# A change to a kernel

A Trainium2 kernel in Tile. Each change is traced through the code before it is run; then its result is given, and at the end why.

## The inputs

The reference program's inputs, by name, type and shape:

~~~text
x: float32 [3125, 256]
src: int32 [103125]
dst: int32 [103125]
edge_attr_64: float32 [103125, 64]
L0_gnn_W_message: float32 [320, 256]
L0_gnn_mlp_W0: float32 [256, 256]
L0_gnn_mlp_b0: float32 [256]
L0_gnn_mlp_W1: float32 [256, 256]
L0_gnn_mlp_b1: float32 [256]
L0_gnn_mlp_W2: float32 [256, 256]
L0_gnn_mlp_b2: float32 [256]
L0_gnn_ln_aggr_scale: float32 [256]
L0_gnn_ln_aggr_bias: float32 [256]
L0_gnn_ln_out_scale: float32 [256]
L0_gnn_ln_out_bias: float32 [256]
L0_mix_Wq: float32 [4, 256, 256]
L0_mix_Wk: float32 [4, 256, 256]
L0_mix_Wv: float32 [4, 256, 256]
L0_mix_Wo: float32 [4, 256, 256]
L0_mix_bo: float32 [4, 256]
L0_mix_ln1_g: float32 [4, 256]
L0_mix_ln1_b: float32 [4, 256]
L0_mix_W1: float32 [4, 256, 1024]
L0_mix_b1: float32 [4, 1024]
L0_mix_W2: float32 [4, 1024, 256]
L0_mix_b2: float32 [4, 256]
L0_mix_ln2_g: float32 [4, 256]
L0_mix_ln2_b: float32 [4, 256]
L0_ffn_W_gat: float32 [256, 16]
L0_ffn_att_src: float32 [4, 4]
L0_ffn_att_dst: float32 [4, 4]
L0_ffn_b_gat: float32 [16]
L0_ffn_ln_gamma: float32 [16]
L0_ffn_ln_beta: float32 [16]
L0_ffn_W1: float32 [4, 256, 512]
L0_ffn_b1: float32 [4, 512]
L0_ffn_W2: float32 [4, 512, 256]
L0_ffn_b2: float32 [4, 256]
L0_ffn_edge_index: int32 [2, 65536]
~~~

## The kernel

This version passes the check below. Parts that the changes do not touch are left out, as marked.

~~~python
from contextlib import ExitStack
import concourse.bass as bass
import concourse.tile as tile
from concourse import mybir
from concourse.masks import make_identity
from concourse._compat import with_exitstack
F32 = mybir.dt.float32
BF16 = mybir.dt.bfloat16
I32 = mybir.dt.int32
F16 = mybir.dt.float16
AF = mybir.ActivationFunctionType
ALU = mybir.AluOpType
AX = mybir.AxisListType
PSUM = bass.MemoryType.PSUM
DRAM = bass.MemoryType.DRAM
P = 128
N = 3125
NT = 25
NP = NT * P
LAST = N - (NT - 1) * P
D = 256
DE = 64
DM = D + DE
E = 103125
KB = 4
EB = KB * P
TM = -(-E // P)
EP = TM * P
NB = -(-EP // EB)
KM = 8
NACC = 3
AR = 26 * P
DEPTH = 4
FF = 1024
HEADS = 8
DH = D // HEADS
E2 = 65536
TE = E2 // P
NEXP = 4
GC = 8
SRC = 4096
LO = 32
H4 = 4
HG = 16
ROW = 24
FEW = 400
NONE = NT * P - 1
FF2 = 512
BIG = 1.0e30
PAIRS = [list(range(c, min(c + 2, NT))) for c in range(0, NT, 2)]
CHUNKS = [list(range(c, min(c + 4, NT))) for c in range(0, NT, 4)]
@with_exitstack
def kernel_body(ctx: ExitStack, tc: tile.TileContext, a: dict, out: bass.AP):
    nc = tc.nc
    ctx.enter_context(nc.allow_non_contiguous_dma(reason="short vectors by partition"))
    V, S, G, T = nc.vector, nc.scalar, nc.gpsimd, nc.tensor
    const = ctx.enter_context(tc.tile_pool(name="const", bufs=1))
    state = ctx.enter_context(tc.tile_pool(name="state", bufs=1))
    small = ctx.enter_context(tc.tile_pool(name="small", bufs=4))
    dram = ctx.enter_context(tc.tile_pool(name="dram", bufs=1, space=DRAM))
    pg = ctx.enter_context(tc.tile_pool(name="pg", bufs=2, space=PSUM))
    pa = ctx.enter_context(tc.tile_pool(name="pa", bufs=3, space=PSUM))
    pt = ctx.enter_context(tc.tile_pool(name="pt", bufs=2, space=PSUM))
    px = ctx.enter_context(tc.tile_pool(name="px", bufs=1, space=PSUM))
    ident = const.tile([P, P], F32, name="ident")
    make_identity(nc, ident)
    ones = const.tile([P, P], F32, name="ones")
    V.memset(ones, 1.0)
    before = const.tile([P, P], F32, name="before")
    G.affine_select(out=before, in_=ones, pattern=[[1, P]], compare_op=ALU.is_gt, fill=0.0,
                    base=0, channel_multiplier=-1)
    after = const.tile([P, P], F32, name="after")
    G.affine_select(out=after, in_=ones, pattern=[[-1, P]], compare_op=ALU.is_gt, fill=0.0,
                    base=0, channel_multiplier=1)
    blocks = const.tile([P, P], F32, name="blocks")
# ... lines 76 to 78 left out
    ones_b = const.tile([65, P], BF16, name="ones_b")
    V.memset(ones_b, 1.0)
    eps5 = const.tile([P, 1], F32, name="eps5")
    V.memset(eps5, 1e-5)
    eps6 = const.tile([P, 1], F32, name="eps6")
    V.memset(eps6, 1e-6)
    spare = const.tile([P, 1], F32, name="spare")
    G.iota(spare, pattern=[[0, 1]], base=N, channel_multiplier=1, allow_small_or_imprecise_dtypes=True)
    ids = const.tile([P, P], F32, name="ids")
    G.iota(ids, pattern=[[1, P]], base=0, channel_multiplier=0, allow_small_or_imprecise_dtypes=True)
    zero = const.tile([P, DE * H4], F32, name="zero")
    V.memset(zero, 0.0)
    def rows(ap, t):
        return ap[t * P:(t + 1) * P, :]
    def stats(src, mv):
        st = small.tile([P, 6], F32, name="bst")
        V.bn_stats(st, src)
        V.bn_aggr(mv, st)
    def rstd_of(mv, eps, r=None):
        k = mv.shape[1]
        r = small.tile([P, 2, 9], F32, name="rstd") if r is None else r
        y = r[:, 0, :k]
        S.activation(y, mv[:, :, 1], AF.Sqrt, bias=eps)
        V.reciprocal(y, y)
        V.scalar_tensor_tensor(r[:, 1, :k], mv[:, :, 0], -1.0, y, op0=ALU.mult, op1=ALU.mult)
        return r
    def normed(dst, src, r, i):
        S.activation(dst, src, AF.Identity, bias=r[:, 1, i:i + 1], scale=r[:, 0, i:i + 1])
    def by_row(pool, vec, n, name):
        t = pool.tile([P, n], F32, name=name)
        nc.sync.dma_start(t, vec.rearrange("(o n) -> o n", o=1).to_broadcast([P, n]))
        return t
    def by_column(pool, vec, c, name):
        t = pool.tile([P, c], F32, name=name)
        nc.sync.dma_start(t, vec.rearrange("(c p) -> p c", p=P))
        return t
    def weight(pool, w, c, n, name):
        t = pool.tile([P, c, n], F32, name=name)
        nc.sync.dma_start(t, w.rearrange("(c p) n -> p c n", p=P))
        return t
    def bias_rows(pool, vec, name, **k):
        full = pool.tile([65, D], F32, name=f"{name}_full", **k)
        nc.sync.dma_start(full, vec.rearrange("(o n) -> o n", o=1).to_broadcast([65, D]))
        parts = pool.tile([65, 2, D], BF16, name=f"{name}_parts", **k)
        part = pool.tile([65, D], BF16, name=f"{name}_part", **k)
# ... lines 124 to 131 left out
    def transposed(dst, tiles, scale=None, bias=None):
        for c in range(2):
            ps = pt.tile([P, 512], F32, name="ps_t")
            for i, src in enumerate(tiles):
                T.transpose(ps[:, i * P:(i + 1) * P], src[:, c * P:(c + 1) * P], ident)
            w = len(tiles) * P
            if scale is None:
                S.copy(dst[:, c, :], ps[:, :w])
            else:
                S.activation(dst[:, c, :], ps[:, :w], AF.Identity, bias=bias[:, c:c + 1], scale=scale[:, c:c + 1])
    xm = state.tile([P, NT, D], F32, name="xm")
    xn_d = dram.tile([NP, D], F32, name="xn_d")
    mv = state.tile([P, NT, 2], F32, name="mv")
    V.memset(xm[:, NT - 1, :], 0.0)
    for c in CHUNKS[:-1]:
        nc.sync.dma_start(xm[:, c[0]:c[-1] + 1, :],
                          a["x"][c[0] * P:(c[-1] + 1) * P, :].rearrange("(c p) d -> p c d", p=P))
    nc.sync.dma_start(xm[:LAST, NT - 1, :], a["x"][(NT - 1) * P:N, :])
    for c in CHUNKS:
        for t in c:
            stats(xm[:, t, :], mv[:, t, :])
        r = rstd_of(mv[:, c[0]:c[-1] + 1, :], eps5)
        for i, t in enumerate(c):
            normed(xm[:, t, :], xm[:, t, :], r, i)
        nc.sync.dma_start(xn_d[c[0] * P:(c[-1] + 1) * P, :].rearrange("(c p) d -> p c d", p=P),
                          xm[:, c[0]:c[-1] + 1, :])
    hT = state.tile([P, 2, NP], F32, name="hT")
    tab = state.tile([P, NT, ROW + 1], F32, name="tab")
    tab_d = dram.tile([NP, ROW], F32, name="tab_d")
    gx_d = dram.tile([NP, D], F32, name="gx_d")
    early = ExitStack()
    so = ctx.enter_context(tc.tile_pool(name="so", bufs=1))
    mx = early.enter_context(tc.tile_pool(name="mx", bufs=1))
    mw = early.enter_context(tc.tile_pool(name="mw", bufs=3))
    mi_open = ExitStack()
    mi = mi_open.enter_context(tc.tile_pool(name="mi", bufs=1))
    run_d = dram.tile([EP + NP, DM], F32, name="run_d")
    nc.sync.dma_start(run_d[EP:, :].rearrange("(p k) c -> p (k c)", p=P).rearrange("p (k c) -> p k c", c=250),
                      zero[:, :250].rearrange("p (o c) -> p o c", o=1).to_broadcast([P, NT * DM // 250, 250]))
    dst_p = a["dst"][:EP].rearrange("(p t) -> p t", t=TM)
    src_i = mi.tile([P, TM], I32, name="src_i")
    nc.sync.dma_start(src_i, a["src"][:EP].rearrange("(p t) -> p t", t=TM))
    dst_h = mi.tile([P, TM], F16, name="dst_h")
    dx = ExitStack()
    dstx = dx.enter_context(tc.tile_pool(name="dx", bufs=1)).tile([P, TM + 1], I32, name="dstx")
    V.memset(dstx[:, 0:1], -1)
    nc.sync.dma_start(dstx[:, 1:], dst_p)
    nc.sync.dma_start(dstx[1:P, 0:1], dst_p[0:P - 1, TM - 1:TM])
    nxt = mi.tile([P, 1], I32, name="nxt")
    V.memset(nxt, -1)
    nc.sync.dma_start(nxt[0:P - 1, :], dst_p[1:P, 0:1])
    stay = mi.tile([P, TM], BF16, name="stay")
    falls = small.tile([P, 1], F32, name="falls")
    V.tensor_tensor(stay, dstx[:, 1:], dstx[:, :TM], op=ALU.is_lt)
    V.tensor_reduce(falls, stay, AX.X, ALU.max)
    V.tensor_tensor(stay, dstx[:, 1:], dstx[:, :TM], op=ALU.is_equal)
    V.tensor_scalar(dst_h, dstx[:, 1:], float(-SRC // 2), None, op0=ALU.add)
    lastd = state.tile([P, 1], F32, name="lastd")
    V.tensor_copy(lastd, dstx[:, TM:])
    prevd = state.tile([P, 1], F32, name="prevd")
    V.tensor_copy(prevd, dstx[:, 0:1])
    never = const.tile([P, 1], F32, name="never")
# ... lines 194 to 196 left out
    cont = state.tile([P, 1], F32, name="cont")
    V.tensor_tensor(cont, dstx[:, TM:], nxt, op=ALU.is_equal)
    dx.close()
    ps = pg.tile([P, DM], F32, name="ps_g")
    T.matmul(ps[:, :1], ones, falls, start=True, stop=True)
    unsorted = state.tile([P, 1], F32, name="unsorted")
    V.tensor_scalar(unsorted, ps[:, :1], 1.0, None, op0=ALU.min)
    in_order = small.tile([P, 1], F32, name="in_order")
    V.tensor_scalar(in_order, unsorted, -1.0, 1.0, op0=ALU.mult, op1=ALU.add)
    V.tensor_tensor(cont, cont, in_order, op=ALU.mult)
    uns_i = state.tile([P, 1], I32, name="uns_i")
    V.tensor_copy(uns_i, unsorted)
    def message_batch(gb, acc, b):
        e0 = b * EB
        ne = min(EB, E - e0)
        row = gb.tile([P, EB], I32, name="g_row")
        nc.sync.dma_start(row, a["dst"][e0:e0 + EB].rearrange("(o n) -> o n", o=1).to_broadcast([P, EB]))
        si = gb.tile([P, KB], I32, name="g_src", bufs=3)
        nc.sync.dma_start(si, a["src"][e0:e0 + EB].rearrange("(p t) -> p t", t=KB))
        di = gb.tile([P, KB], I32, name="g_dst", bufs=3)
        nc.sync.dma_start(di, a["dst"][e0:e0 + EB].rearrange("(p t) -> p t", t=KB))
        m = gb.tile([P, KB, DM], F32, name="g_m", bufs=2)
        if ne < EB:
            V.memset(m[:, :, D:], 0.0)
        full, rest = divmod(ne, KB)
        src = a["edge_attr_64"][e0:e0 + full * KB, :].rearrange("(p t) d -> p t d", t=KB)
        nc.sync.dma_start(m[:full, :, D:], src)
        if rest:
            nc.sync.dma_start(m[full:full + 1, :rest, D:],
                              a["edge_attr_64"][e0 + full * KB:e0 + ne, :].rearrange("(o t) d -> o t d", o=1))
        for t in range(KB):
            G.indirect_dma_start(out=m[:, t, :D], out_offset=None, in_=xn_d,
                                 in_offset=bass.IndirectOffsetOnAxis(ap=si[:, t:t + 1], axis=0))
        same = gb.tile([P, KB, P], F32, name="g_same")
        V.tensor_tensor(same, row.rearrange("p (j t) -> p t j", t=KB),
                        di.rearrange("p (t o) -> p t o", o=1).to_broadcast([P, KB, P]), op=ALU.is_equal)
        seen = gb.tile([P, KB, P], BF16, name="g_seen", bufs=1)
        V.tensor_tensor(seen, same, after.rearrange("p (o j) -> p o j", o=1).to_broadcast([P, KB, P]), op=ALU.mult)
        n_seen = small.tile([P, KB], F32, name="n_seen")
        V.tensor_reduce(n_seen, seen, AX.X, ALU.max)
        away = small.tile([P, KB], F32, name="away")
        V.tensor_scalar(away, di, -1.0, spare, op0=ALU.mult, op1=ALU.add)
        V.tensor_tensor(away, away, n_seen, op=ALU.mult)
        to = gb.tile([P, KB], I32, name="g_to", bufs=3)
        V.tensor_tensor(to, di, away, op=ALU.add)
        for t in range(KB):
            ps = pg.tile([P, DM], F32, name="ps_g")
            T.matmul(ps, same[:, t, :], m[:, t, :], start=True, stop=True)
            o = gb.tile([P, DM], F32, name="g_o", bufs=6)
            S.copy(o, ps)
            G.indirect_dma_start(out=acc[(b * KB + t) % NACC],
                                 out_offset=bass.IndirectOffsetOnAxis(ap=to[:, t:t + 1], axis=0),
                                 in_=o, in_offset=None, compute_op=ALU.add)
    flag = nc.values_load(uns_i[0:1, 0:1], min_val=0, max_val=1)
    with tc.If(flag > 0):
        acc = [dram.tile([AR, DM], F32, name=f"acc{r}") for r in range(NACC)]
        with tc.tile_pool(name="gb", bufs=2) as gb:
            none = gb.tile([P, DM], F32, name="g_o", bufs=6)
            V.memset(none, 0.0)
            for r in range(NACC):
                nc.sync.dma_start(acc[r].rearrange("(p k) c -> p k c", p=P),
                                  none.rearrange("p (o c) -> p o c", o=1).to_broadcast([P, AR // P, DM]))
            for b in range(NB):
                message_batch(gb, acc, b)
            for t in range(NT):
                part = []
                for r in range(NACC):
                    m = gb.tile([P, DM], F32, name="g_part", tag="g_o", bufs=6)
                    nc.sync.dma_start(m, rows(acc[r], t))
                    part.append(m)
                for r in range(1, NACC):
                    V.tensor_tensor(part[0], part[0], part[r], op=ALU.add)
                nc.sync.dma_start(run_d[EP + t * P:EP + (t + 1) * P, :], part[0])
    pairs0 = so.tile([P, TE], I32, name="pairs0", tag="pairs")
    lo = so.tile([P, TE], F16, name="lo")
    hi = so.tile([P, TE], F16, name="hi")
    row_h = dram.tile([TE // GC, GC * P], F16, name="row_h")
    with tc.tile_pool(name="tmp", bufs=1) as tmp:
        e, e_src = (tmp.tile([P, TE], I32, name=f"e_{k}") for k in range(2))
        for k, x in enumerate((e, e_src)):
            nc.sync.dma_start(x, a["L0_ffn_edge_index"][1 - k, :].rearrange("(p t) -> p t", t=TE))
        d = tmp.tile([P, TE], I32, name="digit")
        V.tensor_single_scalar(d, e, 5, op=ALU.logical_shift_right)
        V.tensor_copy(hi, d)
        hi_f = tmp.tile([P, TE], F32, name="hi_f")
        V.tensor_copy(hi_f, d)
        ps = pt.tile([P, 512], F32, name="ps_t")
        for k in range(TE // P):
            T.transpose(ps[:, k * P:(k + 1) * P], hi_f[:, k * P:(k + 1) * P], ident)
        rows_t = so.tile([P, TE], F16, name="rows_t", tag="oh_hi", bufs=2)
        S.copy(rows_t, ps)
        nc.sync.dma_start(row_h.rearrange("(k a) (b e) -> (a b) k e", a=P // GC, e=P),
                          rows_t.rearrange("t (k e) -> t k e", e=P))
        V.tensor_single_scalar(d, e, LO - 1, op=ALU.bitwise_and)
        V.tensor_copy(lo, d)
        V.tensor_scalar(pairs0, e_src, float(N - 1), None, op0=ALU.min)
    bins = const.tile([P, P, GC], F16, name="bins")
    G.iota(bins, pattern=[[1, P], [0, GC]], base=0, channel_multiplier=0, allow_small_or_imprecise_dtypes=True)
    bin_p = const.tile([P, 1], F32, name="bin_p")
    G.iota(bin_p, pattern=[[0, 1]], base=0, channel_multiplier=1, allow_small_or_imprecise_dtypes=True)
    ident_h = const.tile([P, P], F16, name="ident_h")
    V.tensor_copy(ident_h, ident)
    mask = const.tile([P, P], F16, name="mask")
    V.tensor_scalar(mask, before, -1.0, None, op0=ALU.add)
    ones_h = const.tile([P, 1], F16, name="ones_h")
    V.memset(ones_h, 1.0)
    goes = const.tile([P, LO, GC + 1], F16, name="goes")
    V.memset(goes, 1.0)
    V.memset(goes[:, :, 0], 0.0)
    half = const.tile([P, 1], F32, name="half")
    V.memset(half, -E2 / 2)
    last_t = state.tile([P, NT], F32, name="last_t")
    has_m = state.tile([P, NT], F32, name="has_m")
    sum_i = state.tile([P, NT], I32, name="sum_i")
    def etile(name, dt=F32, shape=(P, NT)):
        return mi.tile(list(shape), dt, name=name)
    node_n, prev_t, whole_t, above = (etile(n) for n in ("node_n", "prev_t", "whole_t", "above"))
    cnt2n = etile("cnt2n", shape=(P, 2, NT))
    sums_ps = px.tile([P, LO + 2 * NT], F32, name="sums_ps")
    table, whole_ps, first_ps = sums_ps[:, :LO], sums_ps[:, LO:LO + NT], sums_ps[:, LO + NT:]
    def ends_begin():
        offs = etile("offs")
        G.iota(node_n, pattern=[[P, NT]], base=0, channel_multiplier=1, allow_small_or_imprecise_dtypes=True)
        G.iota(offs, pattern=[[P, NT]], base=0, channel_multiplier=0, allow_small_or_imprecise_dtypes=True)
        V.tensor_scalar(last_t, offs, -1.0, lastd, op0=ALU.mult, op1=ALU.add)
        V.tensor_scalar(prev_t, offs, -1.0, prevd, op0=ALU.mult, op1=ALU.add)
        V.tensor_scalar(whole_t, last_t, never, None, op0=ALU.max)
        V.tensor_scalar(above, node_n, -1.0, SRC // 2 - 0.5, op0=ALU.mult, op1=ALU.add)
    def ends_tile(t):
        buf = so.tile([P, 8 * P], F16, name="ends_buf", tag="hr", bufs=2)
# ... lines 327 to 333 left out
        for k, (c0, c1) in enumerate(((0, TM // 2), (TM // 2, TM))):
            ps = pa.tile([P, 512], F32, name="ps_a")
# ... lines 336 to 339 left out
    d0_f = small.tile([P, 1], F32, name="d0_f", bufs=1)
    f0 = state.tile([P, 2], F32, name="f0")
    d0 = state.tile([P, 1], I32, name="d0")
    first_t = state.tile([P, NT], F32, name="first_t")
    def ends_sum():
# ... lines 345 to 353 left out
        V.scalar_tensor_tensor(cnt, whole_ps, float(TM), cnt, op0=ALU.mult, op1=ALU.add)
        cnt_d = dram.tile([1 + NP, 1], F32, name="cnt_d")
# ... lines 356 to 358 left out
    def ends_done():
        V.tensor_tensor(has_m, cnt, own_n, op=ALU.is_gt)
        V.tensor_scalar(has_m, has_m, unsorted, None, op0=ALU.max)
        V.tensor_scalar(cnt, cnt, -1.0, 0.0, op0=ALU.add, op1=ALU.max)
        V.tensor_scalar(node_n, node_n, float(EP), None, op0=ALU.add)
        V.tensor_tensor(node_n, node_n, cnt, op=ALU.subtract)
        V.scalar_tensor_tensor(cnt, node_n, unsorted, cnt, op0=ALU.mult, op1=ALU.add)
        V.tensor_copy(sum_i, cnt)
    msgs = ExitStack()
    mg = msgs.enter_context(tc.tile_pool(name="mg", bufs=1))
    last_m = state.tile([P, DM], F32, name="last_m")
# ... lines 370 to 379 left out
        src = attr[:full * TM, :].rearrange("(p t) d -> p t d", t=TM)[:, t0:t0 + k, :]
        for p0, p1 in ((0, 112), (112, full)):
# ... lines 382 to 386 left out
    STARTS = list(range(0, TM, KM))
    chunks = []
    def gather_chunk():
        t0 = STARTS[len(chunks)]
        k = min(KM, TM - t0)
        m = mg.tile([P, KM, DM], F32, name="m_run", bufs=3)
        attributes(m, t0, k)
        for t in range(k):
            last_gather[0] = G.indirect_dma_start(
                out=m[:, t, :D], out_offset=None, in_=xn_d,
                in_offset=bass.IndirectOffsetOnAxis(ap=src_i[:, t0 + t:t0 + t + 1], axis=0))
        chunks.append(m)
# ... lines 399 to 417 left out
    FIRST, COLUMN, PIECE = 46.0, 1.38, 0.9
    clock = {"now": 58.0, "columns": 0, "sent": 0}
    pieces = []
    def piece():
        if next(pieces[0], True):
            pieces.pop(0)
        clock["now"] += PIECE
# ... lines 425 to 442 left out
    def message_nodes():
        mi_open.close()
        pw = early.enter_context(tc.tile_pool(name="pw", bufs=1))
        wk2 = early.enter_context(tc.tile_pool(name="wk2", bufs=1))
        wm = pw.tile([P, 3, D], F32, name="wm")
# ... lines 448 to 456 left out
        def fetch(c):
            agg = wk2.tile([P, 2, DM], F32, name="aggr", bufs=3)
            for i, t in enumerate(c):
                last_gather[0] = G.indirect_dma_start(
                    out=agg[:, i, :], out_offset=None, in_=run_d,
                    in_offset=bass.IndirectOffsetOnAxis(ap=sum_i[:, t:t + 1], axis=0))
            fetched[c[0]] = agg
        def pair(c):
            agg = fetched[c[0]]
            k, n0, w = len(c), c[0] * P, len(c) * P
            for i, t in enumerate(c):
                goes_on = wk2.tile([P, P], F32, name="goes_on")
                V.tensor_scalar(goes_on, ids, last_t[:, t:t + 1], cont, op0=ALU.is_equal, op1=ALU.mult)
                ps = pg.tile([P, DM], F32, name="ps_g")
# ... lines 471 to 473 left out
            xr = wk2.tile([P, 2, D], F32, name="xr", bufs=2)
            nc.sync.dma_start(xr[:, :k, :], xn_d[n0:n0 + w, :].rearrange("(c p) d -> p c d", p=P))
            h0 = wk2.tile([P, 2, D], F32, name="h0", bufs=2)
            cmv = small.tile([P, 4, 2], F32, name="cmv")
            for i, t in enumerate(c):
                ps = pt.tile([P, 512], F32, name="ps_t")
# ... lines 480 to 482 left out
                aT = wk2.tile([P, 3, P], F32, name="aT", tag="gh2", bufs=2)
# ... lines 484 to 486 left out
                ps = pa.tile([P, 512], F32, name="ps_a")
# ... lines 488 to 497 left out
            h = wk2.tile([P, 2, 2 * P], F32, name="gh", bufs=2)
            transposed(h[:, :, :w], [h0[:, i, :] for i in range(k)], ga, gab)
            yield False
            for i in range(3):
                h2 = wk2.tile([P, 2, 2 * P], F32, name="gh2", tag="gh2", bufs=2)
                for m in range(2):
                    ps = pa.tile([P, 512], F32, name="ps_a")
# ... lines 505 to 507 left out
                hs = wk2.tile([P, 2, 2 * P], F32, name="gh", bufs=2)
# ... lines 509 to 511 left out
            cmv = small.tile([P, 4, 2], F32, name="cmv")
            for i in range(k):
                ps = pt.tile([P, 512], F32, name="ps_t")
# ... lines 515 to 521 left out
            xin = wk2.tile([P, 2, D], F32, name="xin")
# ... lines 523 to 538 left out
    place = so.tile([P, TE], I32, name="place")
    tv = state.tile([P, 1], F32, name="tv")
    many_i = state.tile([P, 1], I32, name="many_i")
    tv_less, tv_inv, tv_gap = (state.tile([P, 1], F32, name=f"tv_{k}") for k in range(3))
    def laid(dst, r):
        k = r.shape[1]
        part = so.tile([P, 3, 2 * NT], F32, name="laid", tag="own_bin")
        q0, rem, a = part[:, 0, :k].bitcast(I32), part[:, 1, :k], part[:, 2, :k]
        V.tensor_scalar(q0, r, tv_inv, -0.5, op0=ALU.mult, op1=ALU.add)
        V.scalar_tensor_tensor(rem, q0, tv_less, r, op0=ALU.mult, op1=ALU.add)
        V.tensor_scalar(a, rem, tv, None, op0=ALU.is_ge)
        V.scalar_tensor_tensor(a, rem, 0.0, a, op0=ALU.is_lt, op1=ALU.subtract)
        V.tensor_tensor(a, q0, a, op=ALU.subtract)
        V.tensor_scalar(a, a, float(P), tv_gap, op0=ALU.min, op1=ALU.mult)
        V.tensor_tensor(dst, a, r, op=ALU.add)
    by_dst = dram.tile([2 * E2, 1], I32, name="by_dst")
    by_p = by_dst[:E2, :].rearrange("(p t) o -> p (t o)", t=TE)
    nothing = so.tile([P, TE], I32, name="nothing", tag="hr", bufs=2)
    V.memset(nothing, NONE)
    nc.sync.dma_start(by_p, nothing)
    start_d = dram.tile([P, LO], F32, name="start_d")
    clock["placed"] = 0
    def one_hot(t, dig, n, name, bufs):
        o = so.tile([P, n, GC], F16, name=name, bufs=bufs)
        V.tensor_tensor(o, bins[:, :n, :], dig[:, t:t + GC].rearrange("p (o t) -> p o t", o=1).to_broadcast([P, n, GC]),
                        op=ALU.is_equal)
        return o
    def one_hots(t):
        return one_hot(t, hi, P, "oh_hi", 2), one_hot(t, lo, LO, "oh_lo", 3)
    def count_group(t):
        ohh, ohl = one_hots(t)
        for i in range(GC):
            T.matmul(table, ohh[:, :, i], ohl[:, :, i], start=t + i == 0, stop=t + i == TE - 1, skip_group_check=True)
    def split(x, near, rest):
        V.tensor_copy(near, x)
        V.tensor_tensor(rest, x, near, op=ALU.subtract)
    def parts():
        return (so.tile([P, LO], F16, name="near", bufs=3), so.tile([P, LO], F16, name="rest", bufs=2))
    def starts():
        cnt2 = so.tile([P, LO], F32, name="cnt2", tag="base")
        V.tensor_copy(cnt2, table)
        cum2 = so.tile([P, LO], F32, name="cum2", tag="oh_lo", bufs=3)
        V.tensor_tensor_scan(cum2, ones[:, :LO], cnt2, 0.0, op0=ALU.mult, op1=ALU.add)
        ps = pg.tile([P, LO], F32, name="ps_g")
        T.matmul(ps[:, :1], before, cum2[:, LO - 1:], start=True, stop=True)
        V.tensor_tensor(cum2, cum2, cnt2, op=ALU.subtract)
        base2 = so.tile([P, 1], F32, name="base2")
        V.tensor_copy(base2, ps[:, :1])
        V.tensor_scalar(cum2, cum2, base2, None, op0=ALU.add)
        nc.sync.dma_start(start_d, cum2)
        V.tensor_scalar(cum2, cum2, half, None, op0=ALU.add)
        places.append(parts())
        split(cum2, *places[0])
    def place_group(t):
        late = looks.pop() if looks else None
        if t < TE:
            hr = so.tile([P, GC, P], F16, name="hr", bufs=2)
            nc.sync.dma_start(hr.rearrange("p t e -> p (t e)"), row_h[t // GC:t // GC + 1, :].to_broadcast([P, P * GC]))
            ohT = so.tile([P, GC, P], F16, name="ohT", bufs=2)
# ... lines 598 to 600 left out
            cnt = pg.tile([P, LO, GC + 1], F32, name="ps_g")
# ... lines 602 to 604 left out
            run = so.tile([P, LO, GC + 1], F16, name="run", bufs=2)
            V.tensor_tensor_scan(run.rearrange("p l i -> p (l i)"), goes.rearrange("p l i -> p (l i)"),
                                 cnt.rearrange("p l i -> p (l i)"), 0.0, op0=ALU.mult, op1=ALU.add)
            base = so.tile([P, LO], F32, name="base")
# ... lines 609 to 611 left out
            earlier = so.tile([P, GC, P], F16, name="earlier", bufs=2)
            for i0 in range(0, GC, 4):
                ps = pt.tile([P, 4, P], F32, name="ps_t")
# ... lines 615 to 620 left out
        if late:
            t, ohT, ohl, near, run, earlier = late
            look = pg.tile([P, GC, LO], F32, name="ps_g")
# ... lines 624 to 630 left out
            own = so.tile([P, GC, LO], F32, name="own_bin", bufs=1)
# ... lines 632 to 638 left out
    SG = 4 * GC
    number = [so.tile([P, SG], F32, name=f"number{i}") for i in range(2)]
    def send(t):
        with tc.issue_after(last_gather[0].ins):
            i = G.indirect_dma_start(out=by_dst, out_offset=bass.IndirectOffsetOnAxis(ap=place[:, t:t + 1], axis=0),
                                     in_=pairs0[:, t:t + 1], in_offset=None)
        tc.declare_no_dep(i.ins, group="by_dst", reason="each place is written once")
        tc.add_to_no_dep_group("by_dst", i.ins)
# ... lines 647 to 650 left out
    ENDS = 64 + 2 + NT + 6
    jobs.insert(ENDS - 1, (1.0, ends_done))
    N_JOBS = len(jobs)
    HELD = TE // GC - 12
    spare_us = [0.0]
    def beside(us):
        if clock["columns"] < TM and us < 10.0:
            return
        spare_us[0] = min(spare_us[0] + us, 20.0)
        while jobs and jobs[0][0] <= spare_us[0] and (len(jobs) > HELD or clock["columns"] == TM):
            job_us, job = jobs.pop(0)
            spare_us[0] -= job_us
            job()
            pace(job_us)
    QS = DH ** (-0.25)
    groups = {}
    def next_hT(c, g, b, keep=None):
# ... lines 668 to 674 left out
        for i, t in enumerate(c):
            h = mw.tile([P, D], F32, name="hn", bufs=5)
# ... lines 677 to 679 left out
    def finish(c):
        k, n0, w = len(c), c[0] * P, len(c) * P
        cmv = small.tile([P, 4, 2], F32, name="cmv")
        for i0 in range(0, k, 2):
            ts = c[i0:i0 + 2]
            gx = mw.tile([P, 2, D], F32, name="gx", tag="qT", bufs=5)
# ... lines 686 to 691 left out
        for i, t in enumerate(c):
            h = mw.tile([P, D], F32, name="hn", bufs=5)
# ... lines 694 to 696 left out
        for t in c:
            ps = pg.tile([P, HG], F32, name="ps_g")
# ... lines 699 to 701 left out
        for i in range(2):
            prod = small.tile([P, 4, HG], F32, name="prod", bufs=2)
# ... lines 704 to 718 left out
    has = state.tile([P, NT], F32, name="has")
    end_i = state.tile([P, NT], I32, name="end_i")
    start_i = state.tile([P, NT], I32, name="start_i")
    away = state.tile([P, NT], F32, name="away_n")
    G.iota(away, pattern=[[P, NT]], base=E2 + 1, channel_multiplier=1, allow_small_or_imprecise_dtypes=True)
    tgt_d = dram.tile([E2 + 1 + NP, H4 + 1], F32, name="tgt_d")
    zeros = zero.rearrange("p (o h) -> p o h", o=1)
    nc.sync.dma_start(tgt_d[:E2, :].rearrange("(p t) h -> p (t h)", p=P).rearrange("p (a b) -> p a b", b=DE * H4),
                      zeros.to_broadcast([P, TE * (H4 + 1) // (DE * H4), DE * H4]))
    run2_d = dram.tile([E2, ROW], F32, name="run2_d")
    by_edge = run2_d.rearrange("(p t) f -> p t f", t=TE)
    for p0 in range(0, P, 32):
        nc.sync.dma_start(by_edge[p0:p0 + 32, FEW:, :].rearrange("p t f -> p (t f)").rearrange("p (a b) -> p a b", b=128),
                          zeros[p0:p0 + 32, :, :128].to_broadcast([32, (TE - FEW) * ROW // 128, 128]))
    no_node = state.tile([P, 1], F32, name="no_node")
    V.tensor_scalar(no_node, bin_p, LAST - 0.5, -BIG, op0=ALU.is_ge, op1=ALU.mult)
    V.memset(tab[:, :, ROW:], 1.0)
    row0 = so.tile([P, P], F32, name="row0", tag="base")
    start_t = so.tile([P, NT], F32, name="start_t")
    def edge_ranges():
        start = small.tile([P, NT], F32, name="start", bufs=1)
        end = small.tile([P, NT], F32, name="end", bufs=1)
# ... lines 741 to 743 left out
        V.tensor_tensor(has, end, start, op=ALU.is_gt)
        all_n = small.tile([P, 1], F32, name="all_n", bufs=1)
# ... lines 746 to 750 left out
        V.tensor_scalar(tv_gap, tv_less, float(TE), None, op0=ALU.add)
        V.reciprocal(tv_inv, tv)
        V.tensor_scalar(row0, ids, tv, None, op0=ALU.mult)
        V.tensor_copy(start_t, start)
        both = small.tile([P, 2, NT], F32, name="both", bufs=1)
# ... lines 756 to 759 left out
        nodes = small.tile([P, NT], F32, name="nodes", bufs=1)
        V.tensor_scalar(nodes, away, float(-E2 - 1), None, op0=ALU.add)
        V.scalar_tensor_tensor(end, nodes, float(N), has, op0=ALU.is_lt, op1=ALU.mult)
        V.scalar_tensor_tensor(end, nodes, float(N), end, op0=ALU.is_equal, op1=ALU.add)
        V.tensor_tensor(start, both[:, 0, :], away, op=ALU.subtract)
        V.tensor_tensor(start, start, end, op=ALU.mult)
        V.tensor_tensor(start_i, start, away, op=ALU.add)
    edges = {}
    def sorted_edges():
        si = so.tile([P, TE], I32, name="si", tag="oh_hi", bufs=2)
        tc.keep_in_program_order(nc.sync.dma_start(si, by_p))
        edges.update(si=si)
    for t in range(NT):
        stats(xm[:, t, :], mv[:, t, :])
    for l in range(DEPTH):
        g1 = by_column(mx, a["L0_mix_ln1_g"][l], 2, "g1")
        b1n = by_column(mx, a["L0_mix_ln1_b"][l], 2, "b1n")
        wk = weight(mx, a["L0_mix_Wk"][l], 2, D, "wk")
        wv = weight(mx, a["L0_mix_Wv"][l], 2, D, "wv")
        wq = weight(mx, a["L0_mix_Wq"][l], 2, D, "wq")
        wo = weight(mx, a["L0_mix_Wo"][l], 2, D, "wo")
        bo = by_row(mx, a["L0_mix_bo"][l], D, "bo")
        V.tensor_scalar_mul(bo, bo, 1.0 / HEADS)
        g2 = by_column(mx, a["L0_mix_ln2_g"][l], 2, "g2")
        b2n = by_column(mx, a["L0_mix_ln2_b"][l], 2, "b2n")
        w1 = weight(mx, a["L0_mix_W1"][l], 2, FF, "w1")
        b1 = by_column(mx, a["L0_mix_b1"][l], FF // P, "b1")
        w2 = weight(mx, a["L0_mix_W2"][l], FF // P, D, "w2")
        b2s = bias_rows(mx, a["L0_mix_b2"][l], "b2")
        print('K',l,round(clock['now']),clock['columns'],len(jobs),clock['sent'])
        ps = pa.tile([P, 2, D], F32, name="ps_a")
# ... lines 791 to 794 left out
        bwv = small.tile([P, 2], F32, name="bwv", bufs=1)
# ... lines 796 to 798 left out
        ps = pa.tile([P, 2, D], F32, name="ps_a")
        each = mw.tile([P, 2, P], F32, name="each", tag="cT", bufs=1)
# ... lines 801 to 808 left out
        r1 = mx.tile([P, 2, NT], F32, name="r1")
        kT = mx.tile([P, 2, NP], F32, name="kT", tag="kg")
        V.memset(kT[:, :, N:], 0.0)
        kmaxs = small.tile([P, 2, len(CHUNKS)], F32, name="kmaxs", bufs=2)
        for c in CHUNKS:
            next_hT(c, g1, b1n, r1)
            n0, n1 = c[0] * P, min((c[-1] + 1) * P, N)
            for m in range(2):
                ps = pa.tile([P, 512], F32, name="ps_a")
# ... lines 818 to 824 left out
        kmax = small.tile([P, 2], F32, name="kmax")
        V.tensor_reduce(kmax, kmaxs, AX.X, ALU.max)
        V.tensor_scalar_mul(kmax, kmax, -QS)
        ksum = small.tile([P, 2], F32, name="ksum")
# ... lines 829 to 832 left out
        def query(c):
            k, w = len(c), len(c) * P
            ps = pa.tile([P, 2, D], F32, name="ps_a")
# ... lines 836 to 839 left out
            q = mw.tile([P, 2 * HEADS, DH], F32, name="q", bufs=2)
            nh = k * HEADS
            ps_q = ps[:, :k, :].rearrange("p t (h d) -> p (t h) d", h=HEADS)
            qm = small.tile([P, 2 * HEADS, 1], F32, name="qm")
# ... lines 844 to 846 left out
            qs = small.tile([P, 2 * HEADS, 1], F32, name="qs")
# ... lines 848 to 850 left out
            qT = mw.tile([P, 2, 2 * P], F32, name="qT", tag="qT", bufs=5)
            ps = pt.tile([P, 512], F32, name="ps_t")
# ... lines 853 to 859 left out
        AHEAD = 2
        ahead = [query(c) for c in PAIRS[:AHEAD]]
        xk = pg.tile([P, 2, D], F32, name="ps_g")
        for t in range(NT):
            ps = pa.tile([P, 512], F32, name="ps_a")
            for m in range(2):
                T.transpose(ps[:, m * P:(m + 1) * P], kT[:, m, t * P:(t + 1) * P], ident)
            kr = mw.tile([P, D], F32, name="kr", bufs=2)
# ... lines 868 to 875 left out
        xk_s = mw.tile([P, 2, D], F32, name="xk_s", tag="co", bufs=1)
        S.copy(xk_s.rearrange("p a d -> p (a d)"), xk.rearrange("p a d -> p (a d)"))
        ctxT = pg.tile([P, 2, P], F32, name="ps_g")
# ... lines 879 to 882 left out
        cT = mw.tile([P, 2, P], F32, name="cT", bufs=1)
        for m in range(2):
            V.tensor_tensor(cT[:, m, :], ctxT[:, m, :], blocks, op=ALU.mult)
        ps = pa.tile([P, 2, D], F32, name="ps_a")
        for m in range(2):
            T.matmul(ps[:, m, :], cT[:, m, :], wo[:, m, :], start=True, stop=True)
        co = mw.tile([P, 2, D], F32, name="co", bufs=1)
        for m in range(2):
            V.scalar_tensor_tensor(co[:, m, :], ps[:, m, :], ksum[:, m:m + 1], bo, op0=ALU.mult, op1=ALU.add)
        for j, c in enumerate(PAIRS):
# ... lines 893 to 895 left out
            ps = pa.tile([P, 2, D], F32, name="ps_a")
# ... lines 897 to 905 left out
        gT_all = mx.tile([P, 12, 512], F32, name="gT", tag="kg")
        for c in CHUNKS:
# ... lines 908 to 911 left out
            for f in range(FF // P):
                ps = pa.tile([P, 512], F32, name="ps_a")
# ... lines 914 to 925 left out
            for i0 in range(0, len(c), 2):
                ts = c[i0:i0 + 2]
                k = len(ts)
                ps = pa.tile([P, 2, D], F32, name="ps_a")
# ... lines 930 to 947 left out
    yp = ctx.enter_context(tc.tile_pool(name="yp", bufs=1))
    ex = ctx.enter_context(tc.tile_pool(name="ex", bufs=1))
    ga_pool = ctx.enter_context(tc.tile_pool(name="gat", bufs=1))
    y_all = yp.tile([P, NEXP - 1, NT, D], F32, name="y_all")
    def gtile(shape, name, dt=F32, **k):
        return ga_pool.tile(shape, dt, name=name, **k)
    NCH = HG + H4
    CW = 28
    COLS = list(range(0, FEW, 26)) + list(range(FEW, TE, CW)) + [TE]
    N_FEW = COLS.index(FEW)
# ... lines 958 to 962 left out
    def gathered(j):
        rows_c = gtile([P, CW, ROW], "rows_c", bufs=3)
        for t in range(COLS[j], COLS[j + 1]):
            G.indirect_dma_start(out=rows_c[:, t - COLS[j], :], out_offset=None, in_=tab_d,
                                     in_offset=bass.IndirectOffsetOnAxis(ap=si[:, t:t + 1], axis=0))
        return rows_c
# ... lines 969 to 971 left out
    def edge_chunk(j, rows_c, before_c, ends=False):
        def exp(x):
            tc.keep_in_program_order(S.activation(x, x, AF.Exp))
# ... lines 975 to 997 left out
        if j and "summed" in before_c:
            tc.add_manual_dep(landed.ins, before_c["summed"].ins.name, later, reason="these rows come later than those sums")
        V.scalar_tensor_tensor(ev, ev, 0.2, ev, op0=ALU.mult, op1=ALU.max)
# ... lines 1001 to 1025 left out
    def y_of(e, t):
        if e < NEXP - 1:
            return y_all[:, e, t, :]
        c0, i = t // 4 * 512, t % 4
        if t == NT - 1:
            return hT[:, :, c0:c0 + P]
        return hT[:, i // 2, c0 + i % 2 * D:c0 + i % 2 * D + D]
    def expert(e):
# ... lines 1034 to 1037 left out
        for c in CHUNKS:
            w = len(c) * P
            hh = []
            for f in range(FF2 // P):
                ps = pa.tile([P, 512], F32, name="ps_a")
                for kc in range(2):
                    T.matmul(ps[:, :w], we1[:, kc, f * P:(f + 1) * P], hT[:, kc, c[0] * P:c[0] * P + w], start=kc == 0, stop=kc == 1)
                hf = ex.tile([P, 512], F32, name="hf", bufs=5)
                S.activation(hf[:, :w], ps[:, :w], AF.Gelu, bias=be1[:, f:f + 1])
                hh.append(hf)
            for i0 in range(0, len(c), 2):
                ts = c[i0:i0 + 2]
                k = len(ts)
                ps = pt.tile([P, 2, D], F32, name="ps_t")
# ... lines 1052 to 1064 left out
    EACH = NEXP * len(CHUNKS) / N_FEW
# ... lines 1066 to 1081 left out
    def over_partitions(vals, decay, n, op0, op1, init):
        rows_t = []
        for k, v in enumerate((vals, decay)):
            pad = so.tile([P, P], F32, name=f"pad{k}", tag="oh_lo", bufs=3)
            V.memset(pad, 0.0)
            V.tensor_copy(pad[:, :n], v)
            ps = pg.tile([P, P], F32, name="ps_g")
            T.transpose(ps, pad, ident)
            r = so.tile([P, P], F32, name=f"rowk{k}", tag="oh_lo", bufs=3)
# ... lines 1091 to 1096 left out
        for k in range(2):
            ps = pg.tile([P, P], F32, name="ps_g")
# ... lines 1099 to 1123 left out
    NCA = NCH + H4 + 1
# ... lines 1125 to 1128 left out
    sums = so.tile([P, NT, ROW], F32, name="sums", tag="pairs")
    more = so.tile([P, NT, NCH], F32, name="more", tag="ohT", bufs=2)
# ... lines 1131 to 1134 left out
    HALF = 14
    for t0 in (0, NT // 2 + 1):
        t1 = min(t0 + NT // 2 + 1, NT)
        ps = pa.tile([P, NT // 2 + 1, NCA], F32, name="ps_a")
        for t in range(t0, t1):
            goes_in = so.tile([P, P], F32, name="goes_in", tag="oh_lo", bufs=3)
# ... lines 1141 to 1144 left out
    def node(n, name):
        return gtile([P, NT, n], name)
    def wide(x, n):
        return x.rearrange("p (t o) -> p t o", o=1).to_broadcast([P, x.shape[1], n])
    own = node(H4, "own")
    V.tensor_tensor(own, tab[:, :, HG:HG + H4], tab[:, :, HG + H4:ROW], op=ALU.add)
    V.scalar_tensor_tensor(own, own, 0.2, own, op0=ALU.mult, op1=ALU.max)
# ... lines 1152 to 1157 left out
    V.tensor_tensor(mt, mc, own, op=ALU.max)
# ... lines 1159 to 1161 left out
    ag = so.tile([P, NT, HG], F32, name="ag", tag="earlier", bufs=2)
    ag2 = so.tile([P, NT, HG], F32, name="ag2", tag="earlier", bufs=2)
# ... lines 1164 to 1171 left out
    def by_head(x):
        return x.rearrange("p t (h e) -> p t h e", h=H4)
    def gates(t0, t1):
        k = t1 - t0
        def of(x):
            return x[:, t0:t1]
        def each(x):
            return x.rearrange("p t (h o) -> p t h o", o=1).to_broadcast([P, k, H4, 4])
# ... lines 1180 to 1182 left out
        V.tensor_tensor(me_, me_, wide(of(none), H4), op=ALU.add)
        V.tensor_tensor(mt_, mt_, me_, op=ALU.max)
# ... lines 1185 to 1190 left out
        V.tensor_tensor(den_, den_, den2_, op=ALU.add)
        V.tensor_tensor(den_, den_, own_, op=ALU.add)
# ... lines 1193 to 1197 left out
        for src, x in ((more_, mc_), (of(tab), own_)):
# ... lines 1199 to 1217 left out
        V.tensor_tensor(by_head(ag_), sc_j, sc_e, op=ALU.is_gt)
        V.tensor_tensor(by_head(ag2_), sc_j, sc_e, op=ALU.is_equal)
        V.tensor_tensor(ag2_, ag2_, ahead.rearrange("p (o e) j -> p o (e j)", o=1).to_broadcast([P, k, HG]), op=ALU.mult)
        V.tensor_tensor(ag_, ag_, ag2_, op=ALU.add)
        V.tensor_reduce(gate_, by_head(ag_), AX.X, ALU.add)
        V.tensor_scalar(gate_, gate_, 1.5, None, op0=ALU.is_lt)
        V.tensor_reduce(best_, sc_, AX.X, ALU.max)
        V.tensor_tensor(sc_, sc_, best_.to_broadcast([P, k, NEXP]), op=ALU.subtract)
        S.activation(sc_, sc_, AF.Exp)
        V.tensor_tensor(gate_, gate_, sc_, op=ALU.mult)
        V.tensor_reduce(best_, gate_, AX.X, ALU.add)
        V.reciprocal(best_, best_)
        V.tensor_tensor(gate_, gate_, best_.to_broadcast([P, k, NEXP]), op=ALU.mult)
    def shaped(x, y):
        return x.rearrange("p (a d) -> p a d", a=2) if len(y.shape) == 3 else x
    for j, c in enumerate(PAIRS):
        if c[0] % HALF == 0:
            gates(c[0], min(c[0] + HALF, NT))
        for i, t in enumerate(c):
            if j % 3 == 2:
                for e0 in range(0, NEXP, 2):
                    w = so.tile([P, 2, D], F32, name="weighed", tag="hr", bufs=2)
# ... lines 1240 to 1253 left out
def kernel(**inputs):
# ... lines 1255 to 1263 left out
    for name, v in laid.items():
        arrays[f"in_{name}_dram"] = v
        aps[name] = nc.dram_tensor(f"in_{name}_dram", v.shape, mybir.dt.from_np(v.dtype), kind="ExternalInput").ap()
    out = nc.dram_tensor("out_0_dram", (N, D), F32, kind="ExternalOutput").ap()
# ... lines 1268 to 1272 left out
~~~

## The check

Each version is built for the chip and then run in the instruction-level simulator with its race detector on. The run must end, and the outputs must be finite and agree with the reference within bounds. A version can fail by a data race, a semaphore race, a deadlock, NaN or inf, wrong values, a read of memory that it has not written, or a refusal by the build. The simulator fills memory that was never written with NaN and refuses most reads of bytes that still belong to an earlier tile. Tile gives a tile its slot at its first write; tiles of one tag take their slots in the order in which the code first writes them, while other ready work may be reordered; a deadlock over slots is found when the kernel is built.

## Change 1, to the kernel above

~~~diff
--- before.py
+++ after.py
@@ -142,19 +142,6 @@
     xm = state.tile([P, NT, D], F32, name="xm")
     xn_d = dram.tile([NP, D], F32, name="xn_d")
     mv = state.tile([P, NT, 2], F32, name="mv")
-    V.memset(xm[:, NT - 1, :], 0.0)
-    for c in CHUNKS[:-1]:
-        nc.sync.dma_start(xm[:, c[0]:c[-1] + 1, :],
-                          a["x"][c[0] * P:(c[-1] + 1) * P, :].rearrange("(c p) d -> p c d", p=P))
-    nc.sync.dma_start(xm[:LAST, NT - 1, :], a["x"][(NT - 1) * P:N, :])
-    for c in CHUNKS:
-        for t in c:
-            stats(xm[:, t, :], mv[:, t, :])
-        r = rstd_of(mv[:, c[0]:c[-1] + 1, :], eps5)
-        for i, t in enumerate(c):
-            normed(xm[:, t, :], xm[:, t, :], r, i)
-        nc.sync.dma_start(xn_d[c[0] * P:(c[-1] + 1) * P, :].rearrange("(c p) d -> p c d", p=P),
-                          xm[:, c[0]:c[-1] + 1, :])
     hT = state.tile([P, 2, NP], F32, name="hT")
     tab = state.tile([P, NT, ROW + 1], F32, name="tab")
     tab_d = dram.tile([NP, ROW], F32, name="tab_d")
@@ -166,11 +153,7 @@
     mi_open = ExitStack()
     mi = mi_open.enter_context(tc.tile_pool(name="mi", bufs=1))
     run_d = dram.tile([EP + NP, DM], F32, name="run_d")
-    nc.sync.dma_start(run_d[EP:, :].rearrange("(p k) c -> p (k c)", p=P).rearrange("p (k c) -> p k c", c=250),
-                      zero[:, :250].rearrange("p (o c) -> p o c", o=1).to_broadcast([P, NT * DM // 250, 250]))
     dst_p = a["dst"][:EP].rearrange("(p t) -> p t", t=TM)
-    src_i = mi.tile([P, TM], I32, name="src_i")
-    nc.sync.dma_start(src_i, a["src"][:EP].rearrange("(p t) -> p t", t=TM))
     dst_h = mi.tile([P, TM], F16, name="dst_h")
     dx = ExitStack()
     dstx = dx.enter_context(tc.tile_pool(name="dx", bufs=1)).tile([P, TM + 1], I32, name="dstx")
@@ -180,6 +163,13 @@
     nxt = mi.tile([P, 1], I32, name="nxt")
     V.memset(nxt, -1)
     nc.sync.dma_start(nxt[0:P - 1, :], dst_p[1:P, 0:1])
+    V.memset(xm[:, NT - 1, :], 0.0)
+    for c in CHUNKS[:-1]:
+        nc.sync.dma_start(xm[:, c[0]:c[-1] + 1, :],
+                          a["x"][c[0] * P:(c[-1] + 1) * P, :].rearrange("(c p) d -> p c d", p=P))
+    nc.sync.dma_start(xm[:LAST, NT - 1, :], a["x"][(NT - 1) * P:N, :])
+    src_i = mi.tile([P, TM], I32, name="src_i")
+    nc.sync.dma_start(src_i, a["src"][:EP].rearrange("(p t) -> p t", t=TM))
     stay = mi.tile([P, TM], BF16, name="stay")
     falls = small.tile([P, 1], F32, name="falls")
     V.tensor_tensor(stay, dstx[:, 1:], dstx[:, :TM], op=ALU.is_lt)
@@ -206,6 +196,30 @@
     V.tensor_tensor(cont, cont, in_order, op=ALU.mult)
     uns_i = state.tile([P, 1], I32, name="uns_i")
     V.tensor_copy(uns_i, unsorted)
+    def layer_weights(l):
+        w = {"g1": by_column(mx, a["L0_mix_ln1_g"][l], 2, "g1"), "b1n": by_column(mx, a["L0_mix_ln1_b"][l], 2, "b1n")}
+        for k in ("k", "q", "v", "o"):
+            w["w" + k] = weight(mx, a[f"L0_mix_W{k}"][l], 2, D, "w" + k)
+        w["bo"] = by_row(mx, a["L0_mix_bo"][l], D, "bo")
+        return w
+    first_weights = layer_weights(0)
+    for c in CHUNKS:
+        for t in c:
+            stats(xm[:, t, :], mv[:, t, :])
+        r = rstd_of(mv[:, c[0]:c[-1] + 1, :], eps5)
+        for i, t in enumerate(c):
+            normed(xm[:, t, :], xm[:, t, :], r, i)
+        nc.sync.dma_start(xn_d[c[0] * P:(c[-1] + 1) * P, :].rearrange("(c p) d -> p c d", p=P),
+                          xm[:, c[0]:c[-1] + 1, :])
+    for t in range(NT):
+        stats(xm[:, t, :], mv[:, t, :])
+    tmp_open = ExitStack()
+    tmp = tmp_open.enter_context(tc.tile_pool(name="tmp", bufs=1))
+    e, e_src = (tmp.tile([P, TE], I32, name=f"e_{k}") for k in range(2))
+    for k, x in enumerate((e, e_src)):
+        nc.sync.dma_start(x, a["L0_ffn_edge_index"][1 - k, :].rearrange("(p t) -> p t", t=TE))
+    tc.keep_in_program_order(nc.sync.dma_start(run_d[EP:, :].rearrange("(p k) c -> p (k c)", p=P).rearrange("p (k c) -> p k c", c=250),
+                      zero[:, :250].rearrange("p (o c) -> p o c", o=1).to_broadcast([P, NT * DM // 250, 250])))
     def message_batch(gb, acc, b):
         e0 = b * EB
         ne = min(EB, E - e0)
@@ -227,7 +241,7 @@
         for t in range(KB):
             G.indirect_dma_start(out=m[:, t, :D], out_offset=None, in_=xn_d,
                                  in_offset=bass.IndirectOffsetOnAxis(ap=si[:, t:t + 1], axis=0))
-        same = gb.tile([P, KB, P], F32, name="g_same")
+        same = gb.tile([P, KB, P], F32, name="g_same", bufs=1)
         V.tensor_tensor(same, row.rearrange("p (j t) -> p t j", t=KB),
                         di.rearrange("p (t o) -> p t o", o=1).to_broadcast([P, KB, P]), op=ALU.is_equal)
         seen = gb.tile([P, KB, P], BF16, name="g_seen", bufs=1)
@@ -271,25 +285,25 @@
     lo = so.tile([P, TE], F16, name="lo")
     hi = so.tile([P, TE], F16, name="hi")
     row_h = dram.tile([TE // GC, GC * P], F16, name="row_h")
-    with tc.tile_pool(name="tmp", bufs=1) as tmp:
-        e, e_src = (tmp.tile([P, TE], I32, name=f"e_{k}") for k in range(2))
-        for k, x in enumerate((e, e_src)):
-            nc.sync.dma_start(x, a["L0_ffn_edge_index"][1 - k, :].rearrange("(p t) -> p t", t=TE))
-        d = tmp.tile([P, TE], I32, name="digit")
-        V.tensor_single_scalar(d, e, 5, op=ALU.logical_shift_right)
-        V.tensor_copy(hi, d)
-        hi_f = tmp.tile([P, TE], F32, name="hi_f")
-        V.tensor_copy(hi_f, d)
-        ps = pt.tile([P, 512], F32, name="ps_t")
-        for k in range(TE // P):
-            T.transpose(ps[:, k * P:(k + 1) * P], hi_f[:, k * P:(k + 1) * P], ident)
-        rows_t = so.tile([P, TE], F16, name="rows_t", tag="oh_hi", bufs=2)
-        S.copy(rows_t, ps)
-        nc.sync.dma_start(row_h.rearrange("(k a) (b e) -> (a b) k e", a=P // GC, e=P),
-                          rows_t.rearrange("t (k e) -> t k e", e=P))
-        V.tensor_single_scalar(d, e, LO - 1, op=ALU.bitwise_and)
-        V.tensor_copy(lo, d)
-        V.tensor_scalar(pairs0, e_src, float(N - 1), None, op0=ALU.min)
+    tmp2_open = ExitStack()
+    tmp2 = tmp2_open.enter_context(tc.tile_pool(name="tmp2", bufs=1))
+    d = tmp2.tile([P, TE], I32, name="digit")
+    V.tensor_single_scalar(d, e, 5, op=ALU.logical_shift_right)
+    V.tensor_copy(hi, d)
+    hi_f = tmp2.tile([P, TE], F32, name="hi_f")
+    V.tensor_copy(hi_f, d)
+    ps = pt.tile([P, 512], F32, name="ps_t")
+    for k in range(TE // P):
+        T.transpose(ps[:, k * P:(k + 1) * P], hi_f[:, k * P:(k + 1) * P], ident)
+    rows_t = so.tile([P, TE], F16, name="rows_t", tag="oh_hi", bufs=2)
+    S.copy(rows_t, ps)
+    nc.sync.dma_start(row_h.rearrange("(k a) (b e) -> (a b) k e", a=P // GC, e=P),
+                      rows_t.rearrange("t (k e) -> t k e", e=P))
+    V.tensor_single_scalar(d, e, LO - 1, op=ALU.bitwise_and)
+    V.tensor_copy(lo, d)
+    V.tensor_scalar(pairs0, e_src, float(N - 1), None, op0=ALU.min)
+    tmp2_open.close()
+    tmp_open.close()
     bins = const.tile([P, P, GC], F16, name="bins")
     G.iota(bins, pattern=[[1, P], [0, GC]], base=0, channel_multiplier=0, allow_small_or_imprecise_dtypes=True)
     bin_p = const.tile([P, 1], F32, name="bin_p")
@@ -415,8 +429,8 @@
     last_gather = [None]
     for _ in range(3):
         gather_chunk()
-    FIRST, COLUMN, PIECE = 46.0, 1.38, 0.9
-    clock = {"now": 58.0, "columns": 0, "sent": 0}
+    FIRST, COLUMN, PIECE = 44.0, 1.4, 0.9
+    clock = {"now": 45.0, "columns": 0, "sent": 0}
     pieces = []
     def piece():
         if next(pieces[0], True):
@@ -553,9 +567,6 @@
         V.tensor_tensor(dst, a, r, op=ALU.add)
     by_dst = dram.tile([2 * E2, 1], I32, name="by_dst")
     by_p = by_dst[:E2, :].rearrange("(p t) o -> p (t o)", t=TE)
-    nothing = so.tile([P, TE], I32, name="nothing", tag="hr", bufs=2)
-    V.memset(nothing, NONE)
-    nc.sync.dma_start(by_p, nothing)
     start_d = dram.tile([P, LO], F32, name="start_d")
     clock["placed"] = 0
     def one_hot(t, dig, n, name, bufs):
@@ -723,13 +734,8 @@
     G.iota(away, pattern=[[P, NT]], base=E2 + 1, channel_multiplier=1, allow_small_or_imprecise_dtypes=True)
     tgt_d = dram.tile([E2 + 1 + NP, H4 + 1], F32, name="tgt_d")
     zeros = zero.rearrange("p (o h) -> p o h", o=1)
-    nc.sync.dma_start(tgt_d[:E2, :].rearrange("(p t) h -> p (t h)", p=P).rearrange("p (a b) -> p a b", b=DE * H4),
-                      zeros.to_broadcast([P, TE * (H4 + 1) // (DE * H4), DE * H4]))
     run2_d = dram.tile([E2, ROW], F32, name="run2_d")
     by_edge = run2_d.rearrange("(p t) f -> p t f", t=TE)
-    for p0 in range(0, P, 32):
-        nc.sync.dma_start(by_edge[p0:p0 + 32, FEW:, :].rearrange("p t f -> p (t f)").rearrange("p (a b) -> p a b", b=128),
-                          zeros[p0:p0 + 32, :, :128].to_broadcast([32, (TE - FEW) * ROW // 128, 128]))
     no_node = state.tile([P, 1], F32, name="no_node")
     V.tensor_scalar(no_node, bin_p, LAST - 0.5, -BIG, op0=ALU.is_ge, op1=ALU.mult)
     V.memset(tab[:, :, ROW:], 1.0)
@@ -769,16 +775,18 @@
         si = so.tile([P, TE], I32, name="si", tag="oh_hi", bufs=2)
         tc.keep_in_program_order(nc.sync.dma_start(si, by_p))
         edges.update(si=si)
-    for t in range(NT):
-        stats(xm[:, t, :], mv[:, t, :])
     for l in range(DEPTH):
-        g1 = by_column(mx, a["L0_mix_ln1_g"][l], 2, "g1")
-        b1n = by_column(mx, a["L0_mix_ln1_b"][l], 2, "b1n")
-        wk = weight(mx, a["L0_mix_Wk"][l], 2, D, "wk")
-        wv = weight(mx, a["L0_mix_Wv"][l], 2, D, "wv")
-        wq = weight(mx, a["L0_mix_Wq"][l], 2, D, "wq")
-        wo = weight(mx, a["L0_mix_Wo"][l], 2, D, "wo")
-        bo = by_row(mx, a["L0_mix_bo"][l], D, "bo")
+        if l == 1:
+            nothing = so.tile([P, TE], I32, name="nothing", tag="hr", bufs=2)
+            V.memset(nothing, NONE)
+            nc.sync.dma_start(by_p, nothing)
+            nc.sync.dma_start(tgt_d[:E2, :].rearrange("(p t) h -> p (t h)", p=P).rearrange("p (a b) -> p a b", b=DE * H4),
+                              zeros.to_broadcast([P, TE * (H4 + 1) // (DE * H4), DE * H4]))
+            for p0 in range(0, P, 32):
+                nc.sync.dma_start(by_edge[p0:p0 + 32, FEW:, :].rearrange("p t f -> p (t f)").rearrange("p (a b) -> p a b", b=128),
+                                  zeros[p0:p0 + 32, :, :128].to_broadcast([32, (TE - FEW) * ROW // 128, 128]))
+        lw = layer_weights(l) if l else first_weights
+        g1, b1n, wk, wv, wq, wo, bo = (lw[k] for k in ("g1", "b1n", "wk", "wv", "wq", "wo", "bo"))
         V.tensor_scalar_mul(bo, bo, 1.0 / HEADS)
         g2 = by_column(mx, a["L0_mix_ln2_g"][l], 2, "g2")
         b2n = by_column(mx, a["L0_mix_ln2_b"][l], 2, "b2n")
~~~

### Trace

1. Hunks in the diff's order.
 - a: the `xm` loads, first LayerNorm and `xn_d` store leave the top.
 - b: the `run_d[EP:]` zero fill and the `src_i` load leave their place.
 - c: the `xm` loads and `src_i` return after `nxt`.
 - d: `layer_weights`, `first_weights`, the LayerNorm, the second `stats` sweep, `tmp` with `e`/`e_src`, and the `run_d` fill (now in `keep_in_program_order`) arrive before `message_batch`.
 - e: `g_same` takes `bufs=1`.
 - f: the digit code uses `tmp2` for `digit` and `hi_f`; both pools close by hand.
 - g: `FIRST`, `COLUMN` and `clock["now"]` change.
 - h: the `nothing`, `tgt_d` and `run2_d` fills move into layer 1.
 - i: the second `stats` sweep leaves its old place, and each layer takes its weights from a dict.

2. LayerNorm order. The chain is load `xm`, `stats` into `mv`, `rstd_of`, `normed` in place, store to `xn_d`. First chunk is tiles 0 to 3, a middle one 12 to 15, the last `[24]`. For tile 24, `V.memset(xm[:, NT - 1, :], 0.0)` still stands before the DMA to `xm[:LAST, ...]`, with LAST = 3125 - 3072 = 53, so rows 53 to 127 hold zeros and the read is of written bytes. Does any reader of `xm` or `xn_d` now precede them? The lines between the old and new place touch `dstx`, `nxt`, `stay`, `falls`, `cont`, `unsorted` and not `xm`. The first reader of `xn_d` is the gather in `message_batch`, traced inside the `If` after the store. Closed.

3. Second `stats` sweep. It overwrites `mv[:, t, :]` for t = 0..24. Might it destroy a value that `rstd_of` still needs? All seven chunk passes come first in the text, and the sweep's write of `mv` is a WAR on the activation and the `scalar_tensor_tensor`, which Tile tracks. It must see normalised `xm`: `normed(xm[:, t, :], ...)` precedes it, a tracked RAW. No printed line between the old and new place writes `xm` or `mv`. `bst` rotates over four `small` slots, each read by `bn_aggr` at once. Finding: same values.

4. `run_d` fill. It writes rows EP to EP+NP, EP = 806*128 = 103168. The only other printed writer of those rows is the DMA of `part[0]` inside `tc.If(flag > 0)`, later in the text than the fill's new place. The order fill then sums is kept. Its source `zero` has 64*4 = 256 columns and was set in the constants; 250 are used, and NT*DM/250 = 32 repeats. The `keep_in_program_order` call takes a DMA result, as for `si`. Closed by `run_d[EP + t * P:...]` standing after it.

5. `src_i`. Its slot is in `mi`, opened before `dx`; the DMA now comes after the `xm` loads. First use is the `ap=src_i[:, ...]` of `gather_chunk`, far below. Its name is unchanged. Closed.

6. `first_weights`. `mx` is entered well before. The calls produce g1, b1n, wk, wq, wv, wo, bo under the same names as before, by the same helpers. The unpack order `("g1", "b1n", "wk", "wv", "wq", "wo", "bo")` matches the left side by name, though the loads run k, q, v, o. For l = 0 `lw` is `first_weights`; for l = 1..3 a fresh call follows. Could layer 0 be scaled twice? `V.tensor_scalar_mul(bo, bo, 1.0 / HEADS)` runs once per layer on that layer's tile. Could one tag be held for ever? With one slot per name, layer 1's `wk` waits on layer 0's readers, all earlier in the text. Swapping q and v puts no reader behind its own writer. Closed.

7. Pools. Stack order is mi, dx (closed by `dx.close()` before the new code), tmp, gb (opened and closed in the `If`), tmp2, then `tmp2_open.close()` and `tmp_open.close()`. That is last in, first out. `e` and `e_src` are written by DMA before the `If` and read after it by the shift, the `bitwise_and` and the `min`, all before `tmp_open.close()`. No line rebinds `e` in between. `tmp` may take the bytes of `dstx`, whose readers end with `cont`; Tile's release orders that.

8. Space. `tmp` now lives beside `gb`. Printed `gb` bytes per partition: g_row 2*2048 = 4096; g_src, g_dst, g_to 3*32 each (16 padded to 32) = 288; g_m 2*5120 = 10240; g_same 2048; g_seen 1024; g_o 6*1280 = 7680. Sum 25376. Plus `tmp` 2*2048 = 4096 gives 29472. Does that pass the peak already present? `mg` alone holds `m_run` 3*8*320*4 = 30720 over the same lower pools. With two `g_same` slots the sum would have been 31520, above it; with one it stays 1248 below. `tmp` plus `tmp2` is 8192, as the old single pool. The peak does not grow by these lines.

9. `g_same` with one slot. In batch b, `same` is written, read by the `seen` product and by four matmuls; batch b+1 waits for those. None of them waits on batch b+1: each `ps_g` is drained by `S.copy` into `g_o`, drained by the scatter. No cycle.

10. Fill of `by_dst`. Formerly before every `send`; now at l = 1. If a scatter were traced in layer 0, the fill would later overwrite its places with `NONE`. Which lines decide when `send` is called? `pace` is left out, and so are lines 647 to 650. Printed evidence: `jobs` keeps 52 entries (HELD = 64 - 12) until `clock["columns"] == TM`, and 806 columns at 1.4 give about 1128 on that clock, so the gathers fill several layers' time; `beside` also returns early while columns are short and `us < 10.0`. Some twelve place groups could run before, but a place in `place` is not a send. Nothing printed puts a send in layer 0. The suspicion stays open as a risk, not a failure. For a send after the fill, the fill is outside the group `"by_dst"`, so Tile's dependency on it stands.

11. Slot of `nothing`. It has tag `hr`, 512*4 = 2048 bytes, equal to `hr` 8*128*2 and `ends_buf`. At l = 1 its memset may wait for earlier `hr` users; `late` carries `ohT`, `ohl`, `near`, `run`, `earlier` and not `hr`, so nothing holds an `hr` slot into a later job. No deadlock.

12. `tgt_d` and `run2_d` fills. `zeros` is defined before the loop, and `by_edge` too. The real writer of `run2_d` belongs to the edge stage, which needs `tab_d` from `finish`; `finish` itself writes `tgt_d`, and it starts only in layer 3. `gathered` and `edge_chunk` are placed after the loop, so the zeroes land in order before them. Shapes are unchanged: 512*5/256 = 10 and 112*24/128 = 21.

13. Clock. The numbers choose where work such as gathers, jobs and sends is traced. The starting lead over `FIRST` goes from 12 to 1, and columns finish slightly later. Each traced order is still tracked; the drain of remaining work is in omitted lines.

14. Weighing. No step reached a fault. The riskiest new access is the layer-1 fill of `by_p`; it is covered by the `HELD`/`columns == TM` gate and the 806-column gather time rather than by a hard line. The forecast is a pass, with wrong values as the alternative if a send slipped into layer 0.

Verdict before the run: it passes the check (chance of passing: 80 in 100).

### Result

The version passed the check. It also gave the right result on a Trainium2 chip.

## Why change 1 passed

A near version produced NaN or inf:

~~~text
NonfiniteError: run2_d_12806 has 72 nan elements, 2.34375% of the runs that the gather moves
~~~

From that version to this one (the hunks that bear on the fault; 6 others are left out):

~~~diff
--- before.py
+++ after.py
@@ -785,4 +783,7 @@
             nc.sync.dma_start(tgt_d[:E2, :].rearrange("(p t) h -> p (t h)", p=P).rearrange("p (a b) -> p a b", b=DE * H4),
                               zeros.to_broadcast([P, TE * (H4 + 1) // (DE * H4), DE * H4]))
+            for p0 in range(0, P, 32):
+                nc.sync.dma_start(by_edge[p0:p0 + 32, FEW:, :].rearrange("p t f -> p (t f)").rearrange("p (a b) -> p a b", b=128),
+                                  zeros[p0:p0 + 32, :, :128].to_broadcast([32, (TE - FEW) * ROW // 128, 128]))
         lw = layer_weights(l) if l else first_weights
         g1, b1n, wk, wv, wq, wo, bo = (lw[k] for k in ("g1", "b1n", "wk", "wv", "wq", "wo", "bo"))
~~~

The fill most easily lost is the zero of `run2_d`. Its old place before the layers is removed, and it returns under `if l == 1:` as `nc.sync.dma_start(by_edge[p0:p0 + 32, FEW:, :]...`, four writes of 32 partitions, each 21 repeats of 128 zeros (112 columns of 24 values). `zeros` and `by_edge` are set up before the loop, and `gathered` and `edge_chunk` stand after it.

The near version already had the `tgt_d` fill just before the `lw` line, as its context lines show. The printed hunk adds the `by_edge` loop there and removes none, and the six left-out hunks are given as not bearing on the fault, so that version had no such fill. Its message fits: 72 NaN elements are 3 rows of ROW = 24, and 2.34375% is 3 of 128, so three partitions gathered rows of `run2_d` that nothing had written. That these rows lie at columns from `FEW` on, which the edge stage writes only sometimes, is likely; the writer and the gather are in left-out lines.

The rule comes from the check: the simulator fills memory that was never written with NaN. Tile orders a fill that exists but does not supply one that is missing.

The trace in hindsight. The forecast was right. Step 12 decided it: the `run2_d` zeros are still written, with 21 repeats, before the edge stage. It asked only about order and shape, not what would be read without the fill, and step 14 ranked the `by_p` fill as riskier. Steps 10 and 13 rested on `pace` and other left-out lines; "the gathers fill several layers' time" is a guess. Step 12 leaned on `finish` and `edge_chunk`, partly left out. The pass settles step 10's doubt for this run: no early `send` spoiled the result. It also settles the space in step 8 and the slot wait in step 11.

To carry over. When a change moves a zero fill of a DRAM buffer that later writes cover only in part, check that the fill still exists and comes before the first gather, and ask which rows that gather would read unwritten without it.
